# A change to a kernel

A Trainium2 kernel in raw Bass. Each change is traced through the code before it is run; then its result is given, and at the end why.

## The inputs

From the reference program:

~~~python
kernel_name = 'mk_prb_d1_jaxref_r4_4902b3'
_drawn_inputs = setup_inputs
def setup_inputs(seed: int=0):
    np.random.seed(seed)
    _w = jnp.asarray
    def _L0_attn_setup():
        import jax, jax.numpy as jnp
        import numpy as np
        DIM = 256
        H = 16
        HD = DIM // H // 2
        LAMBDA_INIT = 0.8 - 0.6 * float(np.exp(-0.3 * 0))
        EPS = 1e-05
        def _rms_norm(x, w, eps):
            return x * jax.lax.rsqrt(jnp.mean(jnp.square(x), axis=-1, keepdims=True) + eps) * w
        key = jax.random.key(seed)
        ks = jax.random.split(key, 9)
        B, N = (4, 1024)
        return {'x': jax.random.normal(ks[0], (B, N, DIM), jnp.float32), 'w_qkv': jax.random.normal(ks[1], (3 * DIM, DIM), jnp.float32) * 0.02, 'w_proj': jax.random.normal(ks[2], (DIM, DIM), jnp.float32) * 0.02, 'b_proj': jnp.zeros((DIM,), jnp.float32), 'lambda_q1': jax.random.normal(ks[3], (HD,), jnp.float32) * 0.1, 'lambda_k1': jax.random.normal(ks[4], (HD,), jnp.float32) * 0.1, 'lambda_q2': jax.random.normal(ks[5], (HD,), jnp.float32) * 0.1, 'lambda_k2': jax.random.normal(ks[6], (HD,), jnp.float32) * 0.1, 'sub_norm_w': jnp.ones((2 * HD,), jnp.float32)}
    _L0_attn_in = _L0_attn_setup()
    def _L0_ffn_setup():
        import jax, jax.numpy as jnp
        import numpy as np
        B, S, D, E, F = (4, 512, 256, 8, 1024)
        key = jax.random.key(seed)
        k0, k1, k2, k3 = jax.random.split(key, 4)
        x = jax.random.normal(k0, (B, S, D), dtype=jnp.float32)
        wg = jax.random.normal(k1, (D, E), dtype=jnp.float32) * 0.02
        w_gate = jax.random.normal(k2, (E, D, F), dtype=jnp.float32) * 0.02
        w_down = jax.random.normal(k3, (E, F, D), dtype=jnp.float32) * 0.02
        return {'x': x, 'wg': wg, 'w_gate': w_gate, 'w_down': w_down}
    _L0_ffn_in = _L0_ffn_setup()
    _d = {'L0_attn_x': _L0_attn_in['x'], 'L0_attn_w_qkv': _L0_attn_in['w_qkv'], 'L0_attn_w_proj': _L0_attn_in['w_proj'], 'L0_attn_b_proj': _L0_attn_in['b_proj'], 'L0_attn_lambda_q1': _L0_attn_in['lambda_q1'], 'L0_attn_lambda_k1': _L0_attn_in['lambda_k1'], 'L0_attn_lambda_q2': _L0_attn_in['lambda_q2'], 'L0_attn_lambda_k2': _L0_attn_in['lambda_k2'], 'L0_attn_sub_norm_w': _L0_attn_in['sub_norm_w'], 'L0_ffn_wg': _L0_ffn_in['wg'], 'L0_ffn_w_gate': _L0_ffn_in['w_gate'], 'L0_ffn_w_down': _L0_ffn_in['w_down']}
    _x0 = _d['L0_attn_x']
    _d['L0_attn_x'] = jax.random.normal(jax.random.fold_in(jax.random.key(seed), 1), (4, 1024, 256), dtype=_x0.dtype)
    del _x0
    return _d
def setup_inputs(seed=0):
    import zlib
    import numpy as np
    out = dict(_drawn_inputs(seed))
    spreads = {'L0_attn_b_proj': (0.0, 0.1), 'L0_attn_sub_norm_w': (1.0, 0.2)}
    factors = {'L0_attn_lambda_q1': 64.0,
     'L0_attn_lambda_k1': 64.0,
     'L0_attn_lambda_q2': 8.0,
     'L0_attn_lambda_k2': 8.0}
    for name, (base, spread) in spreads.items():
        noise = np.random.default_rng([zlib.crc32(name.encode()), seed]).standard_normal(out[name].shape)
        drawn = base * np.exp(spread * noise) if base else spread * noise
        out[name] = jnp.asarray(drawn.astype(out[name].dtype))
    for name, factor in factors.items():
        out[name] = (out[name] * factor).astype(out[name].dtype)
    return out
~~~

## The kernel

This version passes the check below. Parts that the changes do not touch are left out, as marked.

~~~python
from contextlib import ExitStack
import numpy as np
import concourse.bass as bass
from concourse import mybir
P = 128
F32 = mybir.dt.float32
F32R = mybir.dt.float32r
BF16 = mybir.dt.bfloat16
I32 = mybir.dt.int32
ALU = mybir.AluOpType
ACT = mybir.ActivationFunctionType
AX = mybir.AxisListType
B, N, D = 4, 1024, 256
H, HD = 16, 8
VW = 2 * HD
T = B * N
NT = T // P
TB = N // P
KC = D // P
E, F = 8, 1024
C = 2 * T // E
FC = F // P
G = B * H
NTERM = 6
STACK = NTERM * HD
NEG = 2
# ... lines 27 to 36 left out
KEYS = 64
# ... lines 38 to 42 left out
QUAD = 32
LAMBDA_INIT = 0.8 - 0.6 * float(np.exp(-0.3 * 0))
EPS = 1e-5
SCALE = float(HD) ** -0.5
ROOT_BITS = float(0x5F3759DF)
F32_MAX = float(np.finfo(np.float32).max)
# ... lines 49 to 51 left out
CH = 512
# ... lines 53 to 57 left out
TILES = E * C // P
GROUP = 8
BETWEEN = 18
# ... lines 61 to 66 left out
FIRST_CODE = 134 * 2 ** 7
# ... lines 68 to 70 left out
HALF = 64
SROWS = STACK + NEG
FULL = HALF + SROWS
PIECES = ((0, 25), (25, SROWS), (HALF, HALF + 25), (HALF + 25, FULL))
X_PIECES = 16
def build_program(nc, x, w_qkv_t, w_proj_t, b_proj, lambdas, norm_w, wg, w_gate, w_down, out):
    ctx = ExitStack()
    with ctx:
        def sb(name, shape, dt):
            return ctx.enter_context(nc.sbuf_tensor(name, shape, dt))
        def sem(name):
            return ctx.enter_context(nc.semaphore(name))
        q_stack = nc.dram_tensor("q_stack", (NPART, G, 2, HD, N), BF16, kind="Internal").ap()
        k_stack = nc.dram_tensor("k_stack", (NPART, G, 2, HD, N), BF16, kind="Internal").ap()
# ... lines 85 to 91 stand in the diff
        def at(name, columns, first):
            return nc.alloc_sbuf_tensor_at(name, [P, columns], F32, offset=slab_at + 4 * first)
        def rounded_at(name, columns, first):
            return nc.alloc_sbuf_tensor_at(name, [P, columns], F32R, offset=slab_at + 4 * first)
# ... lines 96 to 111 left out
        v_stage = [slab[:, first:first + V_STAGE].rearrange("p (h t w) -> p h t w", h=H, t=TB)
                   for slab, first in ((arena_v, 2 * W_PART), (arena_v, 2 * W_PART + V_STAGE), (arena_r, 4 * CH))]
        w_ring = [arena[:, 0:4 * W_PART].rearrange("p (w i n) -> p w i n", w=2, i=2) for arena in (arena_v, arena_x)]
        w_parts = [rounded_at(f"w_parts{s}", 4 * W_PART, first)[:, :].rearrange("p (w i n) -> p w i n", w=2, i=2)
                   for s, first in ((0, SLAB_X + SLAB_T), (1, 0))]
# ... lines 117 to 122 left out
        w_qk = sb("w_qk", [P, KC, 2 * D], F32)
        max_qk = [qk_ring[:, k] for k in range(MAX_SLOTS)]
        score_qk = [later_slots[:, k] for k in range(SCORE_SLOTS)]
        w_v_router = sb("w_v_router", [P, KC, D + E], F32)
        w_proj = sb("w_proj", [P, KC, D], F32)
        b_sb = sb("b_sb", [P, D], F32)
# ... lines 129 to 134 left out
        half_factor = sb("half_factor", [P, 2], F32)
        ident = sb("ident", [P, P], F32)
        ident_bf = sb("ident_bf", [P, P], BF16)
# ... lines 138 to 143 stand in the diff
        rstd = sb("rstd", [P, NT], F32)
        logits = sb("logits", [P, NT, E], F32)
        lg_work = sb("lg_work", [P, NT, E], F32)
        lg_rest = sb("lg_rest", [P, NT, E], F32)
        expert_m8 = sb("expert_m8", [P, E], F32)
        token_code = sb("token_code", [P, 2, NT], BF16)
        top = sb("top", [P, 2, NT], F32)
        choice_m8 = sb("choice_m8", [P, 2, NT], F32)
        mask = sb("mask", [P, 2, NT, E], F32)
        mask_bf = sb("mask_bf", [P, 2, NT, E], BF16)
        earlier = sb("earlier", [P, 2, NT + 1, E], BF16)
# ... lines 155 to 158 left out
        loc = sb("loc", [P, 2, NT], F32)
        keep = sb("keep", [P, 2, NT], F32)
        slot = sb("slot", [P, 2, NT], F32)
# ... lines 162 to 168 stand in the diff
        numbers = arena_x[:, 0:2 * W_PART].bitcast(BF16).rearrange("p (n k) -> p n k", n=P)
        low_side = arena_x[:, 2 * W_PART:4 * W_PART].bitcast(BF16).rearrange("p (n k) -> p n k", n=P)
        tile_side = arena_r[:, 4 * CH:8 * CH].bitcast(BF16).rearrange("p (n k) -> p n k", n=TILES)
# ... lines 172 to 174 left out
        rows_out = slabs_r[:, 2, :].rearrange("p (s t d) -> p s t d", s=2, t=4)
# ... lines 176 to 185 left out
        gathered = sb("gathered", [P, 2, 2, D], F32)
# ... lines 187 to 194 left out
        proj_parts = rounded_at("proj_parts", 2 * KC * D, SLAB_X + SLAB_T + SLAB_V + 8 * CH)[:, :].rearrange(
            "p (i k n) -> p i k n", i=2, k=KC)
        banks = ctx.enter_context(nc.psum_tensor("banks", [P, 8, CH], F32))
# ... lines 198 to 200 left out
        OT_BANK = 5
        FIRST_ROWS_BANK, ROWS_BANK = 6, 2
        DOWN_BANK = 6
# ... lines 204 to 209 stand in the diff
        small_in = sem("small_in")
        consts = sem("consts")
        w_proj_ready = sem("w_proj_ready")
# ... lines 213 to 224 left out
        xn_out = sem("xn_out")
        code_step = sem("code_step")
        numbers_ready = sem("numbers_ready")
# ... lines 228 to 233 stand in the diff
        middle_ready = sem("middle_ready")
        parts_ready = sem("parts_ready")
        parts_out = [sem(f"parts_out{i}") for i in range(PARTS)]
# ... lines 237 to 253 left out
        down_psum = sem("down_psum")
        down_copied = sem("down_copied")
        rows_stored = [sem(f"rows_stored{i}") for i in range(2)]
# ... lines 257 to 280 left out
        x_again = [sem(f"x_again{i}") for i in range(B)]
        gather_in = [sem(f"gather_in{i}") for i in range(2)]
        acc_ready = sem("acc_ready")
# ... lines 284 to 298 left out
        ROOT_HEADS = ((0, H), (H, 2 * H), (2 * H, 3 * H), (3 * H, G - 4), (G - 4, G))
# ... lines 300 to 359 left out
        def _(sp):
            w_columns = w_qkv_t.rearrange("(k p) n -> p k n", p=P)
            sp.dma_start(w_v_router[:, :, D:D + E], wg.rearrange("(k p) e -> p k e", p=P)).then_inc(w_v_in, 16)
            for i in range(NT // LN_CHUNK):
# ... lines 364 to 367 left out
                if i == 0:
                    sp.dma_start(w_v_router[:, :, 0:D], w_columns[:, :, 2 * D:3 * D]).then_inc(w_v_in, 16)
            sp.dma_start(w_qk[:], w_columns[:, :, 0:2 * D]).then_inc(w_qk_in, 16)
# ... lines 371 to 374 left out
            def load_gate(e, s):
                sp.dma_start(w_ring[s][:, 0, LO].rearrange("p (k f) -> p k f", k=KC), w_gate[bass.ds(e, 1)].rearrange("e (k p) f -> p (e k) f", p=P)).then_inc(gate_in[s], 16)
# ... lines 377 to 384 left out
            for b in range(B - 1):
                store_rows(b)
            store_v(0)
            store_rows(B - 1)
            load_gate(0, 0)
            for b in range(1, B):
                store_v(b)
            def load_run(g, s, plane, run):
# ... lines 393 to 395 left out
                if plane == 0:
                    rows = q_stack[part:part + 1, g, s].broadcast_to([terms, HD, N])
                else:
                    rows = k_stack[0:terms, g, s]
                sp.dma_start(to, rows).then_inc(max_in[g % MAX_SLOTS], 16)
# ... lines 401 to 413 left out
            def load_score_piece(g, piece):
                k = g % SCORE_SLOTS
                first, last = PIECES[piece]
# ... lines 417 to 420 left out
                sp.dma_start(score_qk[k][first:last], full_stack[g, first:last]).then_inc(score_in[k], 16)
# ... lines 422 to 424 left out
            def neg_rows_in(g):
                k = g % MAX_SLOTS
                sp.wait_ge(neg_turned, g + 1)
                if g < EARLY_HEADS:
                    for s in range(2):
                        rows = max_qk[k][HALF * s + STACK:HALF * s + SROWS, 0, :].rearrange("r (t b i) -> r t b i", b=P // QUAD, i=QUAD)
                        for b in range(P // QUAD):
                            first = QUAD * b + NEG * TB * s
                            sp.dma_start(rows[:, :, b, :], neg_blocks[first:first + NEG * TB, g % 2, :]).then_inc(neg_in[k], 16)
                else:
                    for b in range(P // QUAD):
                        first = HALF * (1 - b // 2) + STACK
                        rows = max_qk[k][first:first + NEG, 0, :].rearrange("r (u b i) -> r u b i", b=2, i=QUAD)
                        sp.dma_start(rows[:, :, b % 2, :], neg_blocks[QUAD * b:QUAD * (b + 1), g % 2, :]).then_inc(neg_in[k], 16)
            def store_piece(g, piece):
                k = g % MAX_SLOTS
                first, last = PIECES[piece]
                if piece == 0:
                    sp.wait_ge(neg_in[k], neg_landed(g))
                sp.dma_start(full_stack[g, first:last], max_qk[k][first:last]).then_inc(full_out[k], 16)
            def load_down(e, s):
                sp.dma_start(w_ring[s][:, 1, LO].rearrange("p (f d) -> p f d", f=FC), w_down[bass.ds(e, 1)].rearrange("e (k p) d -> p (e k) d", p=P)).then_inc(down_in[s], 16)
            def chunk(rows, n):
                return rows[bass.ds(n * CH, CH), :].rearrange("(t p) d -> p t d", p=P)
            for b in range(B):
                for m in range(4):
# ... lines 451 to 454 left out
                    sp.dma_start(stack[:, g0:g0 + H // 2].rearrange("j g s d n -> (g s d) j n"), parts[:, n % PARTS]).then_inc(parts_out[n % PARTS], 16)
                    if n == 2:
                        sp.wait_ge(v_out[0], 32)
# ... lines 458 to 463 stand in the diff
                            sp.wait_ge(parts_out[s], stored_by(s, s))
                    if HEAD_AT <= n < HEAD_AT + 4:
                        load_plane(0, (n - HEAD_AT) // 2, (n - HEAD_AT) % 2)
            for s in range(PARTS):
                sp.wait_ge(parts_out[s], stored_by(4 * B - 1, s))
# ... lines 469 to 471 left out
            def expert_step(n):
# ... lines 473 to 482 left out
                if n < SLOTS:
                    for half in range(2):
                        load_v_half(n, half)
# ... lines 486 to 493 stand in the diff
                    load_down(e + 2, e % 2)
                for h in range(late_heads.start):
                    if join_chunk(h) == n:
                        for piece in range(len(PIECES)):
                            store_piece(h, piece)
            for n in range(2 * E):
                expert_step(n)
# ... lines 501 to 506 stand in the diff
                share = len(runs) // len(phases)
                at = phases.index(phase)
                if at == 0:
# ... lines 510 to 515 stand in the diff
                    if neg_turn_step(h) // STEPS + 1 == g and phase == 0:
                        neg_rows_in(h)
                    if store_step(h) == g:
                        if h < G - 4 and 1 <= phase <= 4:
                            store_piece(h, phase - 1)
                        if h >= G - 4 and phase == 1:
                            for piece in range(len(PIECES)):
                                store_piece(h, piece)
                for h in range(SCORE_SLOTS, G):
                    if score_load_step(h) == g:
                        if h < G - 4 and phase >= 4:
                            load_score_piece(h, phase - 4)
                        if h >= G - 4 and phase in (4, 5):
                            for piece in range(2 * (phase - 4), 2 * (phase - 3)):
                                load_score_piece(h, piece)
                if 1 <= g <= G - SLOTS:
                    if phase == 2:
                        sp.wait_ge(pv_done, KG * g)
                        load_v_half(g - 1 + SLOTS, 0)
                    if phase == 3:
                        load_v_half(g - 1 + SLOTS, 1)
                for h in range(late_heads.start):
                    if g == 0 and join_chunk(h) + 1 >= 2 * E and phase < 4:
                        max_runs(g, h + MAX_SLOTS, phase, (0, 1, 2, 3))
# ... lines 540 to 545 stand in the diff
            def attention_step(g):
                for phase in range(PHASES):
                    attention_phase(g, phase)
# ... lines 549 to 551 left out
                sp.wait_ge(y_ready, t + OUT_TILES)
                sp.dma_start(out_tiles[:, t:t + OUT_TILES, :], acc[:, t:t + OUT_TILES, :]).then_inc(stored, 16)
            sp.wait_ge(stored, 16 * NT // OUT_TILES)
# ... lines 555 to 560 stand in the diff
                                    base=0, pattern=[[-1, P]], channel_multiplier=1).then_inc(consts, 1)
            nc.gpsimd.affine_select(out=ident_bf[:], in_=zeros, compare_op=ALU.not_equal, fill=1.0,
                                    base=0, pattern=[[-1, P]], channel_multiplier=1).then_inc(consts, 1)
            nc.gpsimd.affine_select(out=before[:], in_=zeros, compare_op=ALU.is_ge, fill=1.0,
                                    base=0, pattern=[[-1, P]], channel_multiplier=1).then_inc(consts, 1)
            nc.gpsimd.iota(expert_m8[:], pattern=[[1, E]], base=-E, channel_multiplier=0,
                           allow_small_or_imprecise_dtypes=True).then_inc(consts, 1)
# ... lines 568 to 570 left out
            nc.gpsimd.iota(token_code[:, :, 0:1], pattern=[[0, 2], [0, 1]], base=P, channel_multiplier=1,
                           allow_small_or_imprecise_dtypes=True).then_inc(code_step, 1)
            for k in range(5):
# ... lines 574 to 579 stand in the diff
                s = n % 2
                if n >= 2:
                    pool.wait_ge(rows_t_psum, n - 1)
                for t in range(4):
                    nc.gpsimd.indirect_dma_start(
                        out=rows_in[:, s, t, :], out_offset=None, in_=token_rows,
                        in_offset=bass.IndirectOffsetOnAxis(ap=token_i[:, 4 * n + t:4 * n + t + 1], axis=0)).then_inc(rows_in_s[s], 16)
            pool.wait_ge(xn_out, 16 * B)
            pool.wait_ge(xt_psum, KC * NT // 4)
            for i in range(4):
                nc.gpsimd.iota(numbers[:, i * P // 4:(i + 1) * P // 4, :], pattern=[[1, P // 4], [0, 2 * NT]], base=i * P // 4,
                               channel_multiplier=0, allow_small_or_imprecise_dtypes=True).then_inc(numbers_ready, 1)
            pool.wait_ge(map_ready, 1)
            for n in range(2):
                find_rows(n)
            for s in range(PARTS):
                pool.wait_ge(parts_out[s], stored_by(4 * B - 1, s))
            pool.wait_ge(qk_psum, 4 * B)
            def scale_heads(g):
                pool.wait_ge(inv_ready, g + 1)
                nc.gpsimd.tensor_tensor(inv_sum[:], inv_sum[:], half_factor[:].unsqueeze(2).broadcast_to([P, 2, TB]),
                                        ALU.mult).then_inc(lam_applied, 1)
                pool.wait_ge(lam_applied, g + 1)
                nc.gpsimd.tensor_tensor(o_scaled[:], o_turned_sb[:, :, :, 0:VW],
                                        inv_sum[:].unsqueeze(3).broadcast_to([P, 2, TB, VW]), ALU.mult).then_inc(scaled_ready, 1)
                pool.wait_ge(scaled_ready, g + 1)
                nc.gpsimd.tensor_tensor(o_head[:], o_scaled[:, 0], o_scaled[:, 1], ALU.add).then_inc(o_summed, 1)
# ... lines 607 to 609 left out
            def square_sums(g):
# ... lines 611 to 614 left out
                nc.gpsimd.tensor_tensor(o_square[:], head, head, ALU.mult).then_inc(sq_step, 1)
                w, n = VW // 2, 1
                while w > 1:
                    pool.wait_ge(sq_step, 4 * g + n)
                    nc.gpsimd.tensor_tensor(o_square[:, :, 0:w], o_square[:, :, 0:w], o_square[:, :, w:2 * w],
                                            ALU.add).then_inc(sq_step, 1)
                    w, n = w // 2, n + 1
                pool.wait_ge(sq_step, 4 * g + n)
                nc.gpsimd.tensor_tensor(sq_sum[:, TB * g:TB * (g + 1)], o_square[:, :, 0], o_square[:, :, 1],
                                        ALU.add).then_inc(sq_ready, 1)
            def add_bias(t):
# ... lines 626 to 642 stand in the diff
                for c in range(2):
                    pool.wait_ge(pool_step, 2 * u + 1 + c)
                    if c == 0:
                        pool.wait_ge(xb_ready, u + 1)
                    else:
                        pool.wait_ge(acc_ready, 2 * u + 1)
                    nc.gpsimd.tensor_tensor(acc[:, u, :], acc[:, u, :], gathered[:, u % 2, c, :],
                                            ALU.add).then_inc(acc_ready, 1)
            def refine_root(k):
                z, y, step = square[:, root_columns(k)], inv_rms[:, root_columns(k)], newton[:, root_columns(k)]
                pool.wait_ge(estimated, k + 1)
                for i in range(3):
                    a, b = (-0.5, 1.5) if i < 2 else (-0.5 * VW ** 0.5, 1.5 * VW ** 0.5)
                    done = ROOT_STEPS * k + 4 * i
                    nc.gpsimd.tensor_tensor(step, z, y, ALU.mult).then_inc(root_step, 1)
                    pool.wait_ge(root_step, done + 1)
                    nc.gpsimd.tensor_tensor(step, step, y, ALU.mult).then_inc(root_step, 1)
                    pool.wait_ge(root_step, done + 2)
                    nc.gpsimd.tensor_scalar(step, step, a, b, ALU.mult, ALU.add).then_inc(root_step, 1)
                    pool.wait_ge(root_step, done + 3)
                    nc.gpsimd.tensor_tensor(y, y, step, ALU.mult).then_inc(root_step, 1)
                    pool.wait_ge(root_step, done + 4)
                nc.gpsimd.tensor_tensor(y, y, in_range[:, root_columns(k)], ALU.mult).then_inc(root_step, 1)
            def normalize_heads(k):
                first, last = ROOT_HEADS[k]
                heads = att[:, :, first:last, :]
                factors = inv_rms[:, root_columns(k)].rearrange("p (h t) -> p t h", h=last - first)
                pool.wait_ge(root_step, ROOT_STEPS * (k + 1))
                nc.gpsimd.tensor_tensor(heads, heads, factors.unsqueeze(3).broadcast_to([P, TB, last - first, VW]),
                                        ALU.mult).then_inc(normed, 1)
            def split_projection():
# ... lines 674 to 676 left out
                nc.gpsimd.tensor_tensor(proj_parts[:, LO], w_proj[:], proj_parts[:, HI].bitcast(F32), ALU.subtract).then_inc(proj_split, 1)
            def neg_split(g):
# ... lines 679 to 683 left out
                pool.wait_ge(neg_joined, g + 1)
                if g >= 2:
                    pool.wait_ge(neg_turned, g - 1)
# ... lines 687 to 692 stand in the diff
                                        ALU.subtract).then_inc(hidden_ready, 1)
            def next_weights_low(n):
                s, which = 1 - n // 2 % 2, n % 2
                pool.wait_ge(w_high, n + 1)
                nc.gpsimd.tensor_tensor(w_parts[s][:, which, LO], w_ring[s][:, which, LO], w_parts[s][:, which, HI].bitcast(F32),
                                        ALU.subtract).then_inc(w_low, 1)
            for n in range(2 * E):
# ... lines 700 to 702 left out
                    if join_chunk(h) == n:
                        neg_split(h)
                for f in range(2, FC):
# ... lines 706 to 713 stand in the diff
                        neg_split(h)
                if g + 1 in ROOT_AT:
                    refine_root(ROOT_AT.index(g + 1))
                    normalize_heads(ROOT_AT.index(g + 1))
                scale_heads(g)
                square_sums(g)
                t, c = divmod(g, 2)
                if c == 0:
# ... lines 722 to 728 stand in the diff
            normalize_heads(len(ROOT_AT))
            combine(NT - 1)
        @block.scalar
        def _(act):
# ... lines 733 to 736 left out
            def copy_v(n):
# ... lines 738 to 741 left out
                nc.scalar.copy(v_stage[b % 3][:, :, t, 0:VW], banks[:, 4 + n % 4, 0:D].rearrange("p (h w) -> p h w", h=H))
                nc.scalar.copy(logits[:, n, :], banks[:, 4 + n % 4, D:D + E]).then_inc(v_copied, 1)
            act.wait_ge(consts, 9)
            deviation(0)
            for quad in range(NT // 4 + 1):
                if quad % (LN_CHUNK // 4) == 0 and 4 * quad + LN_CHUNK < NT:
                    deviation(4 * quad // LN_CHUNK + 1)
                if quad < NT // 4:
                    for n in range(KC * quad, KC * (quad + 1)):
                        act.wait_ge(xt_psum, n + 1)
                        nc.scalar.copy(xn_t[:, n % KC, quad * CH:(quad + 1) * CH], banks[:, n % 4, :]).then_inc(xt_ready, 1)
# ... lines 753 to 756 left out
            def rows_t_high(n):
                act.wait_ge(rows_t_psum, n + 1)
                for c in range(KC):
                    nc.scalar.copy(rows_parts[:, HI, c, :], banks[:, rows_bank(n) + c, :]).then_inc(rows_high, 1)
            def part1(n):
# ... lines 762 to 765 left out
                nc.scalar.activation(parts[:, s, 0, :], banks[:, qk_bank(n):qk_bank(n) + 2, :].rearrange("p a n -> p (a n)"),
# ... lines 767 to 775 left out
            for n in range(4 * B):
# ... lines 777 to 779 left out
                if n + 1 < 4 * B:
# ... lines 781 to 798 left out
            for n in range(2 * E):
                for f in range(FC):
                    act.wait_ge(gate_psum, FC * n + f + 1)
                    nc.scalar.activation(hidden[:, LO, f, :], banks[:, f % 2, :], ACT.Gelu).then_inc(gelu_done, 1)
                    act.wait_ge(gelu_done, FC * n + f + 3)
                    nc.scalar.copy(hidden_parts[:, HI, f, :], hidden[:, LO, f, :]).then_inc(hidden_high, 1)
                    if n == 0 and f == 1:
                        middle(4 * B - 1)
                if n // 2 + 1 < E:
                    next_weights_high(n)
                if n + 1 < 2 * E:
# ... lines 810 to 812 left out
            def attention_step(g):
                for i in range(STEPS):
# ... lines 815 to 818 left out
                    nc.scalar.activation(probs[:, kg % PSLOTS, qh, :], banks[:, st_bank(STEPS * g + i), :],
# ... lines 820 to 828 left out
        def _(dve):
            chain = [0]
            def link(ins):
                chain[0] += 1
                ins.then_inc(dve_step, 1)
                dve.wait_ge(dve_step, chain[0])
            def mean_variance(i):
# ... lines 836 to 839 left out
                link(last)
                for t in tiles:
                    last = nc.vector.bn_aggr(mean_var[:, t, :], stats[:, t, :])
                link(last)
                var = mean_var[:, LN_CHUNK * i:LN_CHUNK * (i + 1), 1]
                nc.vector.tensor_scalar(var, var, EPS, None, ALU.add).then_inc(var_ready, 1)
            def normalize(i):
                tiles = slice(LN_CHUNK * i, LN_CHUNK * (i + 1))
                dve.wait_ge(std_ready, i + 1)
                link(nc.vector.reciprocal(rstd[:, tiles], std[:, tiles]))
                for t in range(LN_CHUNK * i, LN_CHUNK * (i + 1)):
                    nc.vector.tensor_scalar(xn[:, t, :], xn[:, t, :], mean_var[:, t, 0:1], rstd[:, t:t + 1],
                                            ALU.subtract, ALU.mult).then_inc(xn_ready, 1)
# ... lines 853 to 858 left out
            link(nc.vector.tensor_tensor(lam_prod[:], lam_in[:, 0::2, :], lam_in[:, 1::2, :], ALU.mult))
            nc.vector.tensor_reduce(lam_sum[:], lam_prod[:], AX.X, ALU.add).then_inc(lam_ready, 1)
            for k in range(KC):
                nc.vector.tensor_scalar(w_proj[:, k, :], w_proj[:, k, :], norm_sb[:, 0:1], 1.0 - LAMBDA_INIT,
                                        ALU.mult, ALU.mult).then_inc(w_proj_ready, 1)
            dve.wait_ge(consts, 10)
            def over_experts(ap, tiles):
                return ap.unsqueeze(2).broadcast_to([P, tiles, E])
            m8 = expert_m8[:].unsqueeze(1).broadcast_to([P, GROUP, E])
            def choose(c, lg, tiles):
                work = lg_work[:, tiles, :]
                link(nc.vector.tensor_reduce(top[:, c, tiles], lg, AX.X, ALU.max))
                link(nc.vector.tensor_tensor(work, lg, over_experts(top[:, c, tiles], GROUP), ALU.is_equal))
                link(nc.vector.tensor_tensor(work, work, m8, ALU.mult))
                link(nc.vector.tensor_reduce(choice_m8[:, c, tiles], work, AX.X, ALU.min))
                link(nc.vector.tensor_tensor(mask[:, c, tiles, :], m8, over_experts(choice_m8[:, c, tiles], GROUP), ALU.is_equal))
            for i in range(NT // GROUP):
# ... lines 876 to 878 left out
                link(nc.vector.scalar_tensor_tensor(out=lg_rest[:, tiles, :], in0=mask[:, 0, tiles, :], scalar=-3.0e38,
                                                    in1=logits[:, tiles, :], op0=ALU.mult, op1=ALU.add))
                choose(1, lg_rest[:, tiles, :], tiles)
                link(nc.vector.tensor_copy(mask_bf[:, :, tiles, :], mask[:, :, tiles, :]))
                for t in range(GROUP * i, GROUP * (i + 1)):
                    last = nc.vector.tensor_tensor(earlier[:, :, t + 1, :], earlier[:, :, t, :], mask_bf[:, :, t, :], ALU.add)
                    if t + 1 < NT:
                        link(last)
            last.then_inc(mask_ready, 1)
            link(nc.vector.tensor_tensor(lg_rest[:], logits[:], over_experts(top[:, 0, :], NT), ALU.subtract))
            nc.vector.tensor_tensor(gate_exp[:], top[:, 1, :], top[:, 0, :], ALU.subtract).then_inc(exp_in, 1)
            def split_rest(n):
                s = n % 2
                dve.wait_ge(part1_ready, n + 1)
                nc.vector.scalar_tensor_tensor(out=rest[:, s, :], in0=banks[:, qk_bank(n):qk_bank(n) + 2, :].rearrange("p a n -> p (a n)"),
                                               scalar=SCALE if n % 4 < 2 else 1.0, in1=parts[:, n % PARTS, 0, :],
                                               op0=ALU.mult, op1=ALU.subtract).then_inc(rest_ready, 1)
            def split_low(n):
                dve.wait_ge(middle_ready, n + 1)
                nc.vector.tensor_tensor(parts[:, n % PARTS, 2, :], rest[:, n % 2, :], parts[:, n % PARTS, 1, :],
                                        ALU.subtract).then_inc(parts_ready, 1)
            def find_slots():
                dve.wait_ge(count_psum, 1)
                link(nc.vector.tensor_tensor(where, banks[:, WHERE_BANK, :].rearrange("p (c t e) -> p c t e", c=2, t=NT), mask[:], ALU.mult))
                link(nc.vector.tensor_reduce(loc[:], where, AX.X, ALU.add))
                link(nc.vector.tensor_scalar(keep[:], loc[:], float(C), None, ALU.is_lt))
# ... lines 905 to 911 stand in the diff
                nc.vector.scalar_tensor_tensor(out=low_bf[:], in0=slot_tile[:], scalar=-float(P), in1=slot[:],
                                               op0=ALU.mult, op1=ALU.add)
                link(nc.vector.scalar_tensor_tensor(out=tile_bf[:], in0=slot_tile[:], scalar=1.0, in1=keep[:],
                                                    op0=ALU.add, op1=ALU.mult))
            def over(ap, rows):
                return ap[:].rearrange("p c t -> p (c t)").unsqueeze(1).broadcast_to([P, rows, 2 * NT])
            HALF_S, QUARTER = TILES // 2, P // 4
            def tile_is(h):
                rows = slice(h * HALF_S, (h + 1) * HALF_S)
                nc.vector.tensor_tensor(tile_side[:, rows, :], numbers[:, rows.start + 1:rows.stop + 1, :], over(tile_bf, HALF_S),
# ... lines 922 to 928 stand in the diff
            def low_is(q):
                rows = slice(q * QUARTER, (q + 1) * QUARTER)
                nc.vector.tensor_tensor(low_side[:, rows, :], numbers[:, rows, :], over(low_bf, QUARTER),
# ... lines 932 to 940 stand in the diff
                    nc.vector.tensor_tensor(rows_parts[:, LO, c, :], banks[:, rows_bank(n) + c, :], rows_parts[:, HI, c, :].bitcast(F32),
                                            ALU.subtract).then_inc(rows_t_ready, 1)
            def first_weights_low(which):
                dve.wait_ge(first_high, which + 1)
                nc.vector.tensor_tensor(w_parts[0][:, which, LO], w_ring[0][:, which, LO], w_parts[0][:, which, HI].bitcast(F32),
                                        ALU.subtract).then_inc(first_low, 1)
            for n in range(4 * B):
# ... lines 948 to 964 left out
                if n + 1 < 4 * B:
# ... lines 966 to 970 left out
            def choice_gates():
                dve.wait_ge(exp_out, 3)
                link(nc.vector.tensor_reduce(gate_sum[:], lg_rest[:], AX.X, ALU.add))
                link(nc.vector.reciprocal(gates[:, 0, :], gate_sum[:]))
                link(nc.vector.tensor_tensor(gates[:, 1, :], gate_exp[:], gates[:, 0, :], ALU.mult))
                link(nc.vector.tensor_tensor(gate_sum[:], gates[:, 0, :], gates[:, 1, :], ALU.add))
                link(nc.vector.tensor_scalar(gate_sum[:], gate_sum[:], 1e-9, None, ALU.max))
                link(nc.vector.reciprocal(gate_exp[:], gate_sum[:]))
                for c in range(2):
                    link(nc.vector.tensor_tensor(gates[:, c, :], gates[:, c, :], gate_exp[:], ALU.mult))
                link(nc.vector.tensor_tensor(lam_diff[:], lam_exp[:, 1:2], lam_exp[:, 0:1], ALU.subtract))
                nc.vector.memset(half_factor[:, 0:1], O_DOWN)
                link(nc.vector.tensor_scalar(half_factor[:, 1:2], lam_diff[:], -LAMBDA_INIT, O_DOWN, ALU.add, ALU.mult))
                link(nc.vector.tensor_tensor(gates[:], gates[:], keep[:], ALU.mult))
            def smax(m):
# ... lines 986 to 990 left out
                nc.vector.tensor_reduce(halves[:, :, j // 2], banks[:, smax_bank(m):smax_bank(m) + 2, :],
                                        AX.X, ALU.max, negate=True).then_inc(smax_done, 1)
            def half_max(n):
# ... lines 994 to 997 left out
                nc.vector.tensor_reduce(row_half[:, g % 2, h, u:u + 1], banks[:, half_bank(n), :],
# ... lines 999 to 1013 left out
            def down_sum(n, t):
                bank = DOWN_BANK + t % 2
                dve.wait_ge(down_psum, 4 * n + t + 1)
                nc.vector.tensor_reduce(rows_out[:, n % 2, t, :], banks[:, bank, :].rearrange("p (i d) -> p d i", i=2), AX.X,
                                        ALU.add).then_inc(down_copied, 1)
            def expert_step(n):
                e, s = n // 2, n % 2
                first = BETWEEN * n
# ... lines 1022 to 1024 left out
                for j in range(3):
                    smax(first + j)
                if n == 0:
                    split_low(4 * B - 1)
                for j in range(3, 6):
                    smax(first + j)
                for h in range(late_heads.start):
                    if join_chunk(h) == n:
                        neg_turn(h)
                for j in range(6, 12):
                    smax(first + j)
# ... lines 1036 to 1042 stand in the diff
                down_sum(n, 1)
                down_sum(n, 2)
                for j in range(15, 18):
                    smax(first + j)
# ... lines 1047 to 1052 stand in the diff
            nc.vector.memset(o_columns(), 0.0).then_inc(o_cleared, 1)
            def o_turn(g):
                dve.wait_ge(pv_done, KG * (g + 1))
# ... lines 1056 to 1060 left out
            def estimate_root(k):
# ... lines 1062 to 1064 left out
                link(nc.vector.tensor_scalar(square[:, columns], sq_sum[:, columns], EPS * VW * O_DOWN ** 2, None, ALU.add))
                nc.vector.tensor_scalar(inv_rms[:, columns].bitcast(I32), square[:, columns].bitcast(I32), -0.5, ROOT_BITS,
                                        ALU.mult, ALU.add).then_inc(estimated, 1)
            def add_projected(t):
                dve.wait_ge(acc_ready, 2 * t + 2)
                dve.wait_ge(y_psum, t + 1)
                nc.vector.tensor_tensor(acc[:, t, :], banks[:, Y_BANKS[t % 3], 0:D], acc[:, t, :], ALU.add).then_inc(y_ready, 1)
# ... lines 1072 to 1090 left out
            def tile_low(t):
                dve.wait_ge(ot_copied, t + 1)
                nc.vector.tensor_tensor(o_parts[:, t % OT_SLOTS, LO], ot_bank(t), o_parts[:, t % OT_SLOTS, HI].bitcast(F32),
                                        ALU.subtract).then_inc(ot_ready, 1)
# ... lines 1095 to 1106 left out
        def _(pe):
            pe.wait_ge(consts, 4)
            def v_and_logits(quad):
                for n in range(4 * quad, 4 * quad + 4):
                    if n >= 4:
                        pe.wait_ge(v_copied, n - 3)
                    for c in range(KC):
                        mm = pe.matmul(banks[:, 4 + n % 4, 0:D + E], xn_t[:, c, n * P:(n + 1) * P], w_v_router[:, c, :],
                                       start=(c == 0), stop=(c == KC - 1))
                    mm.then_inc(v_psum, 1)
            for quad in range(NT // 4 + 1):
                if quad < NT // 4:
                    pe.wait_ge(xn_ready, 4 * quad + 4)
                    for n in range(KC * quad, KC * (quad + 1)):
                        if n >= 4:
                            pe.wait_ge(xt_ready, n - 3)
                        for i in range(4):
                            mm = pe.transpose(banks[:, n % 4, i * P:(i + 1) * P],
# ... lines 1125 to 1131 left out
            def count_earlier():
                pe.wait_ge(mask_ready, 1)
                counts = banks[:, WHERE_BANK, :]
                pe.matmul(counts, before[:], mask_bf[:].rearrange("p c t e -> p (c t e)"), start=True, stop=False)
                pe.matmul(counts, ones_bf[:, 0:P], earlier[:, :, 0:NT, :], start=False, stop=False)
                pe.matmul(counts[:, NT * E:2 * NT * E], ones_bf[:, 0:P], earlier[:, 0, NT, :].unsqueeze(1).broadcast_to([P, NT, E]),
                          start=False, stop=True).then_inc(count_psum, 1)
            def map_slots():
                pe.wait_ge(sides_ready, SIDES)
                for k in range(2 * NT):
                    mm = pe.matmul(banks[:, MAP_BANK, 0:TILES], low_side[:, :, k], tile_side[:, :, k],
# ... lines 1143 to 1195 left out
            def smax_matmuls(m):
                g, j = divmod(m, 2 * TB)
                qt, h = j // 2, j % 2
                for s in range(2):
                    rows = slice(HALF * s, HALF * s + STACK)
# ... lines 1201 to 1203 left out
            def half_scores(n):
# ... lines 1205 to 1209 left out
                for c in range(2):
                    for s in range(2):
                        rows = slice(HALF * s, HALF * s + STACK)
# ... lines 1213 to 1217 left out
            def scores_t(g, kg, qh):
                i = 2 * kg + qh
                pe.wait_ge(exp_done, STEPS * g + i + 1)
                for c in range(2):
                    for s in range(2):
                        rows = slice(HALF * s, HALF * s + SROWS)
# ... lines 1224 to 1228 left out
            def pv(g, kg):
# ... lines 1230 to 1233 left out
                for c in range(4):
                    columns = slice(c % 2 * CH // 2, (c % 2 + 1) * CH // 2)
                    for s in range(2):
                        rows = slice(KEYS * s, KEYS * (s + 1))
# ... lines 1238 to 1241 left out
            def down_tile(n, f, t):
# ... lines 1243 to 1246 left out
                if t >= 2 and f == 0:
                    pe.wait_ge(down_copied, 4 * n + t - 1)
# ... lines 1249 to 1253 left out
                if f == FC - 1:
                    mm.then_inc(down_psum, 1)
            def expert_step(n):
                e = n // 2
                if n % 2 == 0:
                    if e == 0:
                        pe.wait_ge(rest_ready, 4 * B - 1)
# ... lines 1261 to 1266 left out
                for f in range(FC):
# ... lines 1268 to 1273 left out
                    if n == 0 and f == 0:
                        pe.wait_ge(rest_ready, 4 * B)
# ... lines 1276 to 1313 left out
            pe.wait_ge(down_copied, 8 * E)
# ... lines 1315 to 1391 left out
~~~

## The check

Each version is built for the chip and then run in the instruction-level simulator with its race detector on. The run must end, and the outputs must be finite and agree with the reference within bounds. A version can fail by a data race, a semaphore race, a deadlock, NaN or inf, wrong values, a read of memory that it has not written, or a refusal by the build. The simulator fills memory that was never written with NaN and refuses most reads of bytes that still belong to an earlier tile.

## Change 1, to the kernel above

~~~diff
--- before.py
+++ after.py
@@ -85,7 +85,7 @@
         full_stack = nc.dram_tensor("full_stack", (G, FULL, 2, N), BF16, kind="Internal").ap()
         v_heads = nc.dram_tensor("v_heads", (G, P, TB, VP), F32, kind="Internal").ap()
         token_rows = nc.dram_tensor("token_rows", (T, D), F32, kind="Internal").ap()
-        expert_rows = nc.dram_tensor("expert_rows", (E * C, D), F32, kind="Internal").ap()
+        chosen_rows = nc.dram_tensor("chosen_rows", (2 * T + E * C, D), F32, kind="Internal").ap()
         SLAB_X, SLAB_T, SLAB_V, SLAB_R = NT * D, KC * T, 2 * W_PART + 2 * H * TB * VP, 3 * 4 * CH
         slab_at = -(-nc.sbuf_base // 32) * 32
         sb("slab", [P, SLAB_X + SLAB_T + SLAB_V + SLAB_R], F32)
@@ -138,6 +138,7 @@
         before = sb("before", [P, P], BF16)
         ones_bf = sb("ones_bf", [P, N], BF16)
         zeros = slabs_r[:, 2, CH:CH + P]
+        no_row = sb("no_row", [P, D], F32)
         stats = sb("stats", [P, NT, 6], F32)
         mean_var = sb("mean_var", [P, NT, 2], F32)
         std = sb("std", [P, NT], F32)
@@ -162,7 +163,9 @@
         slot_tile = sb("slot_tile", [P, 2, NT], F32)
         low_bf = sb("low_bf", [P, 2, NT], BF16)
         tile_bf = sb("tile_bf", [P, 2, NT], BF16)
-        slot_i = sb("slot_i", [P, 2, NT], I32)
+        second = sb("second", [P, TILES], F32)
+        spare = sb("spare", [P, TILES], F32)
+        target_i = sb("target_i", [P, TILES], I32)
         token = sb("token", [P, TILES], F32)
         unused = sb("unused", [P, 1], F32)
         token_i = sb("token_i", [P, TILES], I32)
@@ -204,6 +207,7 @@
         WHERE_BANK, MAP_BANK = 6, 7
         OT_TURN_BANK, Y_BANKS = 2, (0, 7, 5)
         LEAD = 2
+        CLEAR_FROM = 8
         x_in = [sem(f"x_in{i}") for i in range(4)]
         w_v_in = sem("w_v_in")
         w_qk_in = sem("w_qk_in")
@@ -228,6 +232,10 @@
         sides_ready = sem("sides_ready")
         map_psum = sem("map_psum")
         map_ready = sem("map_ready")
+        spare_ready = sem("spare_ready")
+        target_ready = sem("target_ready")
+        no_row_ready = sem("no_row_ready")
+        rows_cleared = sem("rows_cleared")
         qk_psum = sem("qk_psum")
         part1_ready = sem("part1_ready")
         rest_ready = sem("rest_ready")
@@ -458,6 +466,12 @@
                         for s in (1, 2):
                             sp.wait_ge(v_out[s], 16)
                         load_down(0, 0)
+                    if n >= CLEAR_FROM:
+                        rows = 2 * T // (4 * B - CLEAR_FROM)
+                        first = rows * (n - CLEAR_FROM)
+                        sp.wait_ge(no_row_ready, 1)
+                        sp.dma_start(chosen_rows[first:first + rows].rearrange("(j p) d -> p j d", p=P),
+                                     no_row[:].unsqueeze(1).broadcast_to([P, rows // P, D])).then_inc(rows_cleared, 16)
                     if n == HEAD_AT:
                         sp.wait_ge(ones_set, 1)
                         for s in (0, 2):
@@ -486,8 +500,6 @@
                 for h in range(late_heads.start):
                     if join_chunk(h) == n:
                         neg_rows_in(h)
-                sp.wait_ge(down_copied, 4 * n + 4)
-                sp.dma_start(chunk(expert_rows, n), rows_out[:, s]).then_inc(rows_stored[s], 16)
                 if s == 1 and e + 2 < E:
                     sp.wait_ge(down_psum, 4 * n + 4)
                     load_gate(e + 2, e % 2)
@@ -501,6 +513,8 @@
             X_TILES = NT // X_PIECES
             def load_x(j):
                 tiles = slice(X_TILES * j, X_TILES * (j + 1))
+                if j == 0:
+                    sp.wait_ge(down_psum, 8 * E)
                 sp.dma_start(acc[:, tiles, :], x_tiles[:, tiles, :]).then_inc(x_again[j * B // X_PIECES], 16)
             def max_runs(g, h, phase, phases):
                 runs = [(s, plane, run) for s in range(2) for plane in range(2) for run in range(len(RUNS))]
@@ -510,6 +524,13 @@
                     free_for_max(h)
                 for s, plane, run in runs[share * at:share * (at + 1)]:
                     load_run(h, s, plane, run)
+            def load_chosen(t):
+                if t == 0:
+                    for s in range(2):
+                        sp.wait_ge(rows_stored[s], 64 * E)
+                if t >= 2:
+                    sp.wait_ge(acc_ready, 2 * (t - 1))
+                sp.dma_start(gathered[:, t % 2], chosen_rows[0:2 * T].rearrange("(c t p) d -> t p c d", c=2, p=P)[t]).then_inc(gather_in[t % 2], 16)
             def attention_phase(g, phase):
                 from_first(sp, st_psum, STEPS * g + STEPS // PHASES * phase)
                 for h in late_heads:
@@ -540,6 +561,8 @@
                 for h in late_heads:
                     if store_step(h) == g and h + MAX_SLOTS < G and phase >= 5:
                         max_runs(g, h + MAX_SLOTS, phase, (5, 6, 7))
+                if g % 2 == 1 and phase == 6:
+                    load_chosen(g // 2)
                 for j in range(X_PIECES):
                     if (g, phase) == ((0, 2 * j) if j < X_PIECES // B else (j, 0)):
                         load_x(j)
@@ -555,6 +578,7 @@
         @block.gpsimd
         def _(pool):
             nc.gpsimd.memset(zeros, 0.0).then_inc(consts, 1)
+            nc.gpsimd.memset(no_row[:], 0.0).then_inc(no_row_ready, 1)
             nc.gpsimd.memset(ones_bf[:], 1.0).then_inc(consts, 1)
             pool.wait_ge(consts, 2)
             nc.gpsimd.affine_select(out=ident[:], in_=zeros, compare_op=ALU.not_equal, fill=1.0,
@@ -574,6 +598,10 @@
                 pool.wait_ge(code_step, k + 1)
                 nc.gpsimd.tensor_scalar(token_code[:, :, 2 ** k:2 ** (k + 1)], token_code[:, :, 0:2 ** k], 2.0 ** 2 ** k, None,
                                         ALU.mult).then_inc(code_step, 1)
+            pool.wait_ge(code_step, 6)
+            nc.gpsimd.tensor_scalar(token_code[:, 1, :], token_code[:, 1, :], 2.0 ** NT, None, ALU.mult).then_inc(code_step, 1)
+            nc.gpsimd.iota(spare[:], pattern=[[P, TILES]], base=2 * T + 1, channel_multiplier=1,
+                           allow_small_or_imprecise_dtypes=True).then_inc(spare_ready, 1)
             for k in range(MAX_SLOTS):
                 nc.gpsimd.memset(max_qk[k], 1.0).then_inc(ones_set, 1)
             def find_rows(n):
@@ -626,17 +654,8 @@
                 if t % TB == 0:
                     pool.wait_ge(x_again[t // TB], 16 * X_PIECES // B)
                 nc.gpsimd.tensor_tensor(acc[:, t, :], acc[:, t, :], b_sb[:], ALU.add).then_inc(xb_ready, 1)
-            def gather(t, c):
-                if t == 0 and c == 0:
-                    for s in range(2):
-                        pool.wait_ge(rows_stored[s], 16 * E)
-                if t >= 2:
-                    pool.wait_ge(acc_ready, 2 * (t - 1))
-                nc.gpsimd.indirect_dma_start(
-                    out=gathered[:, t % 2, c, :], out_offset=None, in_=expert_rows,
-                    in_offset=bass.IndirectOffsetOnAxis(ap=slot_i[:, c, t:t + 1], axis=0)).then_inc(gather_in[t % 2], 16)
             def combine(u):
-                pool.wait_ge(gather_in[u % 2], 32 * (u // 2 + 1))
+                pool.wait_ge(gather_in[u % 2], 16 * (u // 2 + 1))
                 for c in range(2):
                     nc.gpsimd.tensor_scalar(gathered[:, u % 2, c, :], gathered[:, u % 2, c, :],
                                             gates[:, c, u:u + 1], None, ALU.mult).then_inc(pool_step, 1)
@@ -687,6 +706,16 @@
                 nc.gpsimd.tensor_tensor(high, whole, one, ALU.mult).then_inc(neg_ready, 1)
                 pool.wait_ge(neg_ready, 2 * g + 1)
                 nc.gpsimd.tensor_tensor(low, whole, high, ALU.subtract).then_inc(neg_ready, 1)
+            def scatter_rows(n):
+                s = n % 2
+                if n == 0:
+                    pool.wait_ge(target_ready, 1)
+                    pool.wait_ge(rows_cleared, 16 * (4 * B - CLEAR_FROM))
+                for t in range(4):
+                    pool.wait_ge(down_copied, 4 * n + t + 1)
+                    nc.gpsimd.indirect_dma_start(
+                        out=chosen_rows, out_offset=bass.IndirectOffsetOnAxis(ap=target_i[:, 4 * n + t:4 * n + t + 1], axis=0),
+                        in_=rows_out[:, s, t, :], in_offset=None).then_inc(rows_stored[s], 16)
             def hidden_low(n, f):
                 pool.wait_ge(hidden_high, FC * n + f + 1)
                 nc.gpsimd.tensor_tensor(hidden_parts[:, LO, f, :], hidden[:, LO, f, :], hidden_parts[:, HI, f, :].bitcast(F32),
@@ -706,8 +735,11 @@
                     hidden_low(n, f)
                 if n // 2 + 1 < E:
                     next_weights_low(n)
+                if n > 0:
+                    scatter_rows(n - 1)
                 if n + 2 < 2 * E:
                     find_rows(n + 2)
+            scatter_rows(2 * E - 1)
             for g in range(G):
                 for h in late_heads:
                     if (g == 0 or invert_step(g - 1) < join_step(h)) and join_step(h) <= invert_step(g):
@@ -722,7 +754,6 @@
                     if t > 0:
                         combine(t - 1)
                     add_bias(t)
-                gather(t, c)
                 if g == PROJ_SPLIT_AT:
                     split_projection()
             refine_root(len(ROOT_AT))
@@ -905,7 +936,6 @@
                 link(nc.vector.tensor_scalar(loc[:], loc[:], float(C - 1), None, ALU.min))
                 link(nc.vector.tensor_scalar(slot[:], choice_m8[:], float(E), float(C), ALU.add, ALU.mult))
                 link(nc.vector.tensor_tensor(slot[:], slot[:], loc[:], ALU.add))
-                nc.vector.tensor_copy(slot_i[:], slot[:])
                 link(nc.vector.tensor_scalar(slot_tile[:], slot[:], 0.5 - P / 2, 1.0 / P, ALU.add, ALU.mult))
                 link(nc.vector.tensor_scalar(slot_tile[:], slot_tile[:], TO_INTEGER, None, ALU.add))
                 link(nc.vector.tensor_scalar(slot_tile[:], slot_tile[:], TO_INTEGER, None, ALU.subtract))
@@ -922,7 +952,7 @@
                                         ALU.is_equal).then_inc(sides_ready, 1)
             def tile_tokens(h):
                 rows = slice(h * HALF_S, (h + 1) * HALF_S)
-                dve.wait_ge(code_step, 6)
+                dve.wait_ge(code_step, 7)
                 dve.wait_ge(sides_ready, 6)
                 nc.vector.tensor_tensor(tile_side[:, rows, :], tile_side[:, rows, :], over(token_code, HALF_S),
                                         ALU.mult).then_inc(sides_ready, 1)
@@ -932,9 +962,17 @@
                                         ALU.is_equal).then_inc(sides_ready, 1)
             def find_tokens():
                 dve.wait_ge(map_psum, 1)
-                link(nc.vector.tensor_scalar(token[:], banks[:, MAP_BANK, 0:TILES].bitcast(I32), FIRST_CODE * 2.0 ** 16, 2.0 ** -16,
+                link(nc.vector.tensor_scalar(token[:], banks[:, MAP_BANK, 0:TILES].bitcast(I32), (FIRST_CODE - 1) * 2.0 ** 16, 2.0 ** -16,
                                              ALU.max, ALU.mult))
-                nc.vector.tensor_scalar(token_i[:], token[:], -float(FIRST_CODE), None, ALU.add).then_inc(map_ready, 1)
+                link(nc.vector.tensor_scalar(token[:], token[:], -float(FIRST_CODE), None, ALU.add))
+                link(nc.vector.tensor_scalar(second[:], token[:], float(T), float(T), ALU.is_ge, ALU.mult))
+                nc.vector.scalar_tensor_tensor(out=token_i[:], in0=token[:], scalar=0.0, in1=second[:],
+                                               op0=ALU.max, op1=ALU.subtract).then_inc(map_ready, 1)
+            def find_targets():
+                dve.wait_ge(spare_ready, 1)
+                link(nc.vector.scalar_tensor_tensor(out=spare[:], in0=token[:], scalar=0.0, in1=spare[:],
+                                                    op0=ALU.is_lt, op1=ALU.mult))
+                nc.vector.tensor_tensor(target_i[:], token[:], spare[:], ALU.add).then_inc(target_ready, 1)
             def rows_t_low(n):
                 for c in range(KC):
                     dve.wait_ge(rows_high, KC * n + c + 1)
@@ -1036,7 +1074,7 @@
                 if n + 1 < 2 * E:
                     rows_t_low(n + 1)
                 if n >= 2:
-                    dve.wait_ge(rows_stored[s], 16 * e)
+                    dve.wait_ge(rows_stored[s], 64 * e)
                 down_sum(n, 0)
                 for j in range(12, 15):
                     smax(first + j)
@@ -1047,6 +1085,7 @@
                 down_sum(n, 3)
                 if n == 0:
                     choice_gates()
+                    find_targets()
             for n in range(2 * E):
                 expert_step(n)
             dve.wait_ge(down_copied, 8 * E)
~~~

### Trace

1. Hunks in order.
- DRAM `expert_rows` (8192 rows) becomes `chosen_rows` (8192 + 8192 rows).
- SBUF gains `no_row` (1024 B), `second`, `spare`, `target_i` (256 B each), and loses `slot_i` (256 B).
- `CLEAR_FROM = 8` and four semaphores are added: `spare_ready`, `target_ready`, `no_row_ready`, `rows_cleared`.
- SP issues clears for n = 8..15. The row store and its `down_copied` wait leave `expert_step`.
- `load_x(0)` waits on `down_psum`. `load_chosen` is new and is called at odd g, phase 6.
- Pool memsets `no_row`, scales the second half of `token_code`, and fills `spare`. `gather` goes, `combine` waits for 16 per visit, and `scatter_rows` is added.
- DVE drops `slot_i`, waits `code_step` 7, decodes tokens anew, adds `find_targets`, and waits `rows_stored` at 64e.

2. Token codes. The iota gives 128 + p, and the doubling gives (128 + p)·2^t. Its upper 16 bits are (134 + t)·128 + p, so subtracting `FIRST_CODE` gives 128t + p. The new factor 2^32 raises the exponent to 134 + 32 + t, giving 4096 + token. The largest exponent is 197, finite in bf16 and fp32. Each slot receives one nonzero product, so the sum stays exact.

3. `code_step` counts 1 + 5 = 6. Pool waits for 6, scales, and reaches 7. `tile_tokens` waits for 7, so the in-place scaling is seen complete.

4. Decode. An empty slot holds 0, and the max with `(FIRST_CODE - 1) * 2.0 ** 16` yields 17150·65536 or the like, always exact in fp32, giving token -1. (The constant is 17152 - 1 = 17151, since 134·128 = 17152; 17150 was a slip.) `second` is 4096 for tokens from 4096 upward, and `token_i` = max(token, 0) - second: 0 for empty, 0..4095 otherwise. All three intermediate writes go through `link`, so the same-engine reads are waited for.

5. Targets. `spare` starts at 8193 + 128j + p. For an empty slot the target is -1 + 8193 + slot = 8192 + slot, at most 16383, inside 16384 rows. A used slot goes to c·4096 + token. Are indices unique within one scatter? Each (token, choice) holds one slot and each empty slot has its own spare row, so yes. The Trainium skill requires exactly that of a scatter. `spare_ready` precedes the DVE read; `link` orders `spare` before `target_i`; `target_ready` precedes the scatter.

6. Layout. Slot 128·tile + p sits at `rows_out[:, s, t]` with tile 4n + t, and `target_i` uses column 4n + t. The read view `(c t p) d -> t p c d`, indexed by t, is [P, 2, D], matching `gathered[:, t % 2]`.

7. Dropped tokens: their rows are never scattered. Are they unwritten? The clear writes 1024 rows for each of eight values of n, covering 0..8191. Source is [P, 8, D], a broadcast read, and each destination row is named once. Pool waits for 128 = 16·8 before the first scatter. The zero times a zero gate is finite. Spare rows are not read.

8. `rows_stored`. Four scatters add 64 per n. At n = 2, DVE waits for 64, all of n = 0; at n = 15, e = 7, it waits for 448, the seven earlier odd steps. Could a later scatter fill the count early? Scatter n waits `down_copied` 4n + 1, which comes after that DVE wait. The final total is 8·64 = 512 = 64E. Closed.

9. Deadlock in the expert phase. DVE step n needs scatter n - 2, issued in Pool iteration n - 1 after that iteration's hidden and weight work. That scatter needs `down_copied` through DVE step n - 2, and scatter 0 also `target_ready` and `rows_cleared`. Step 0's `find_targets` precedes Pool iteration 1's wait. Pool's `scatter_rows(15)` needs DVE step 15, which needs scatter 13, from iteration 14. No circle appears.

10. Removed SP wait on `down_copied`. Weight reloads still wait `down_psum` 4n + 4. For `acc`, which may share bytes with weights, `load_x(0)` waits `down_psum` 64, i.e. 16·4, after the last PE read. The max-slot and piece transfers have waits of their own, such as `neg_in` and `neg_turned`; `free_for_max` and the body of the V loads are left out.

11. `load_chosen`. At t = 0 SP waits both `rows_stored` totals. At t = 2 it waits `acc_ready` 2, which is `combine(0)` complete, so `gathered[:, 0]` is free. At t = 31 it waits 60, from `combine(29)` at Pool's g = 60, while SP stands at g = 63. `combine(31)` runs after the loop and waits `gather_in[1]` at 16·16 = 256, the sixteenth load. A load on one parity cannot be issued before the previous one is consumed, so the semaphore is sound.

12. `proj_parts` starts at the third slab of `arena_r`, the bytes of `rows_out`. Pool's old `gather(0, 0)` held the `rows_stored` wait before `split_projection`; that is removed. What orders it now? From g = 2 Pool runs `combine(0)`, which waits on `gather_in[0]`, raised by the DMA that SP issued after both totals. So the order holds if `PROJ_SPLIT_AT` is at least 2. Its value and the first lines of the split are left out.

13. `gates` are written in DVE step 0. Pool has waited for `down_copied` 5 and more, incremented later by DVE, before any `combine`. `choice_gates` ends with `link`, so its writes are complete.

14. Do scatters race each other? Nothing orders these scatters in flight, and all name `chosen_rows` as output. Their actual rows are disjoint, across DMAs too, since each (c, token) has one slot. The clears are ordered before all of them and the reads after. A detector that took the whole tensor for each scatter would object; the printed lines show no real overlap.

15. Space grows by 1536 B per partition; the total cannot be formed. Four more semaphores also fit no visible sum. Memset and iota on SBUF are legal for Pool, and the DVE operations have at most one PSUM input.

16. Weighing: arithmetic, counts and order close on the printed lines. The riskiest new access is the set of unordered scatters into `chosen_rows`, closed by the disjoint targets of `find_targets`, with `rows_cleared` and `rows_stored` around them. The remaining doubts are the detector's view of indirect writes, the hidden `PROJ_SPLIT_AT`, and the space. The forecast is a pass.

Verdict before the run: it passes the check (chance of passing: 75 in 100).

### Result

The version passed the check. It also gave the right result on a Trainium2 chip.

## Why change 1 passed

A near version failed with a data race:

~~~text
RaceCondition: Single-core race (core 0)
WRITE(arena_x_49) without proper synchronization with prior op READ(w_parts1_55) which is PE instruction #2640, but this WRITE is only synchronized with PE instructions through #2637. The current op is SDMA packets on HWDGE queue of SP (qSPDynamicHW) engines 0,1,2,3,4,5,6,7,8,9,10,11,12,13,14,15 (#502 on engine 0).
Prior Instruction I-20232 :  PE Matmult out=[dt.float32@banks_set+512:[[4096, 128], [1, 512]]] in=[dt.float32r@rows_parts_56_set+1024:[[2048, 128], [1, 512]], dt.float32r@w_parts1_55_set+384:[[8192, 128], [1, 128]]] start_tensor_calc=False stop_tensor_calc=False tile_size=(128, 128) tile_position=(0, 0) 
[cut]
~~~

From that version to this one:

~~~diff
--- before.py
+++ after.py
@@ -514,4 +514,6 @@
             def load_x(j):
                 tiles = slice(X_TILES * j, X_TILES * (j + 1))
+                if j == 0:
+                    sp.wait_ge(down_psum, 8 * E)
                 sp.dma_start(acc[:, tiles, :], x_tiles[:, tiles, :]).then_inc(x_again[j * B // X_PIECES], 16)
             def max_runs(g, h, phase, phases):
~~~

The easiest place to break was the removed SP pair `sp.wait_ge(down_copied, 4 * n + 4)` and the store of `expert_rows`. At n = 15 that wait asked for 64. DVE raises `down_copied` only after `down_psum`, so it also held SP behind PE's last expert matmuls. `w_parts` slot 1 is placed at slab offset 0, and the last expert, e = 7, uses it. `load_x` then overwrites those bytes through `acc`.

The other printed wait on `down_psum` in that loop, `sp.wait_ge(down_psum, 4 * n + 4)`, last applies at n = 11 and reaches 48. The new `sp.wait_ge(down_psum, 8 * E)` asks for 64, raised by the last down matmul. By the Trainium skill's TensorE page matmuls start and complete in program order, so the earlier gate matmuls have read their weights too.

The near version differs only by lacking that wait. Its message names it: an SP queue DMA writing `arena_x_49` against PE #2640 reading `w_parts1_55` (a matmul with `rows_parts`, likely a gate matmul), with SP covered only through #2637. The deciding rule, that a DMA's overwrite of bytes that another engine's compute reads needs a wait covering the last reader, comes from the message and the code. The scatters hold because their rows are disjoint and bracketed by `rows_cleared` and `rows_stored`.

The trace in hindsight. Step 10 decided it: it took up the removed `down_copied` wait and closed it with `load_x(0)` waiting for `down_psum` 64, "after the last PE read". It said only that `acc` may share bytes with weights; the message confirms that overlap. The final weighing put the scatters first instead. 

Steps 10 and 12 rested partly on left-out lines (`free_for_max`, the body of the V loads, `PROJ_SPLIT_AT`), and step 15 left the space total open. The simulator pass settles that the build found space and that its detector accepted the unordered scatters into disjoint rows of step 14. The chip run gave the right result.

To carry over. When a store is moved off a queue, list what its removed wait also ordered on that queue: here the next DMA over the aliased weight bytes needed its own wait for the last matmul that reads them.
